# A change to a kernel

A Trainium2 kernel in raw Bass. Each change is traced through the code before it is run; then its result is given, and at the end why.

## The inputs

From the reference program:

~~~python
kernel_name = 'mk_metaformer_d1_conv_nchw256_r2_3d605d'
~~~

The reference program's inputs, by name, type and shape:

~~~text
x: float32 [16, 128, 32, 32]
L0_conv_m1_Win: float32 [2048, 1024]
L0_conv_m1_convw: float32 [1024, 1, 4]
L0_conv_m1_convb: float32 [1024]
L0_conv_m1_Wx: float32 [68, 1024]
L0_conv_m1_Wdt: float32 [1024, 64]
L0_conv_m1_bdt: float32 [1024]
L0_conv_m1_Alog: float32 [1024, 2]
L0_conv_m1_D: float32 [1024]
L0_conv_m1_Wout: float32 [1024, 1024]
L0_conv_m2_Win: float32 [2048, 1024]
L0_conv_m2_convw: float32 [1024, 1, 4]
L0_conv_m2_convb: float32 [1024]
L0_conv_m2_Wx: float32 [68, 1024]
L0_conv_m2_Wdt: float32 [1024, 64]
L0_conv_m2_bdt: float32 [1024]
L0_conv_m2_Alog: float32 [1024, 2]
L0_conv_m2_D: float32 [1024]
L0_conv_m2_Wout: float32 [1024, 1024]
L0_conv_ln1_g: float32 [1024]
L0_conv_ln1_b: float32 [1024]
L0_conv_ln2_g: float32 [1024]
L0_conv_ln2_b: float32 [1024]
L0_conv_W_mid: float32 [128, 128]
L0_conv_W_spa: float32 [1024, 1024]
L0_conv_b_spa: float32 [1024]
L0_conv_W_res: float32 [128, 128]
L0_ffn_W_gat: float32 [128, 16]
L0_ffn_att_src: float32 [4, 4]
L0_ffn_att_dst: float32 [4, 4]
L0_ffn_b_gat: float32 [16]
L0_ffn_ln_gamma: float32 [16]
L0_ffn_ln_beta: float32 [16]
L0_ffn_W1: float32 [4, 128, 256]
L0_ffn_b1: float32 [4, 256]
L0_ffn_W2: float32 [4, 256, 128]
L0_ffn_b2: float32 [4, 128]
L0_ffn_edge_index: int32 [2, 524288]
~~~

## The kernel

This version passes the check below. Parts that the changes do not touch are left out, as marked.

~~~python
from contextlib import ExitStack
import concourse.bass as bass
from concourse import mybir
ALU = mybir.AluOpType
ACT = mybir.ActivationFunctionType
AX = mybir.AxisListType
F32 = mybir.dt.float32
BF16 = mybir.dt.bfloat16
I32 = mybir.dt.int32
P = 128
LOG_P = 7
B, C, S = 16, 128, 1024
NT = B * C
KC = S // P
DTR, NST, DCONV = 64, 2, 4
XD = DTR + 2 * NST
QW = 512
NQ = NT // QW
HALF = S // QW
M = B * S
LOG_M = 14
NE = 524288
BINS = M // P
HEADS, EXP = 4, 4
H16 = HEADS * EXP
FH = 2
D2 = 256
BIG = 1e30
LOG_E, LOG_F = 19, 12
KF = 1 << LOG_F
KEY_BIAS = 1 << 30
KEY_DST = 15
KEY_EDGE = 1 << 14
LAST_KEY = 0x60000000
KEY_LAST = 14
NO_KEY = 0x70000000
UP, BOTH, FLIP, TURN = range(4)
TB = 8
# ... lines 39 to 44 stand in the diff
OUTS = SUMS + HEADS
class Chain:
    def __init__(self, eng, sem, base=0):
        self.eng, self.sem, self.base, self.n = eng, sem, base, 0
    def mark(self, ins):
        self.n += 1
        ins.then_inc(self.sem, 1)
        return self.n
    def wait(self, mark):
        self.eng.wait_ge(self.sem, self.base + mark)
    def __call__(self, ins, wait_apart=None):
        self.n += 1
        ins.then_inc(self.sem, 1)
        if wait_apart:
            wait_apart(self.eng, (self.sem, self.base + self.n))
        else:
            self.eng.wait_ge(self.sem, self.base + self.n)
    def end(self, per):
        assert self.n == per, (self.n, per)
def sort_plan():
    plan = []
    for k in range(1, LOG_E + 1):
        if k >= LOG_F:
            plan.append((FLIP, LOG_F - 1, k - LOG_F))
        if k > LOG_F:
            plan.append((TURN, LOG_F - 1, 0))
            plan += [(UP, LOG_F - 1, b) for b in range(k - LOG_F - 1, -1, -1)]
            plan += [(UP, LOG_F - 1 if b < LOG_F - 1 else b - 1, b) for b in range(LOG_F - 1, LOG_P - 1, -1)]
            plan.append((TURN, LOG_F - 1, 0))
        for b in range((LOG_P if k > LOG_F else k) - 1, -1, -1):
            plan.append((BOTH, k, b) if k < LOG_F else (UP, LOG_F - 1 if b < LOG_F - 1 else b - 1, b))
    return plan
def sides(keys, s, b, half):
    r = 1 << b
    if s > b:
        at = keys.rearrange("p (n s m b r) -> p n s m b r", s=2, m=1 << (s - b - 1), b=2, r=r)
        return [at[:, :, half, :, x, :] for x in range(2)]
    at = keys.rearrange("p (b s r) -> p b s r", b=2, s=2)
    return [at[:, x, half, :] for x in range(2)]
NI = 2 * NQ
NJ = KC * NI
SCAN_AT = 9
OUT_AT = 18
UNITS = 6
SEARCH = KC * (NI - 1) + 4
TOK_AT = KC * NI + 2
DIRECT = B - 4
STEPS = TOK_AT + B + 2
PRE_TICKS = 5
TICKS = 3
PACKETS = 7
TURN_LAG = (0, 2, 4)
WIN, WOUT = 3, 4
PAIRS = 9
FIRST_LAST = (2 * PAIRS + 1) * FR
PADS = -(-FIRST_LAST // P)
NQ_ALL = B * S // QW
SLOTS = 7
AHEAD = 8
CH = QW // P
def image_end(n):
    return KC * (n // 4) + OUT_AT + (KC * (n % 4) + KC - 1) // UNITS
def sort_places(plan):
    stages, groups = {}, {}
    tick, turn, last = 0, 0, None
    def place(n):
        return (n // PRE_TICKS - B, n % PRE_TICKS) if n < B * PRE_TICKS else divmod(n - B * PRE_TICKS, TICKS)
    for n, (kind, _, _) in enumerate(plan):
        if kind == TURN:
            t, q = last
            first = PACKETS * (t + 1) + TURN_LAG[min(q, TICKS - 1)]
            for g in range(KF // QW):
                groups[divmod(first + g, PACKETS)] = (turn, g)
            turn += 1
# ... lines 119 to 130 left out
def program(nc, a, stop=99):
# ... lines 132 to 139 left out
    with ctx:
# ... lines 141 to 145 left out
        sorted_d, first_d, len_d, sums_d, r_d, sz_d, xt_d, v_d, tab_d = (
            scr[k] for k in ("sorted", "first", "len", "sums", "r", "sz", "xt", "v", "tab"))
        s_passed = sem("s_passed")
        def wait_apart(eng, *waits):
            for sem_, n in waits:
                eng.wait_ge(sem_, n)
            eng.sem_inc(s_passed, 1)
# ... lines 153 to 158 left out
        rounds_i = sb("rounds_i", [1, 1], I32)
# ... lines 160 to 177 left out
        with ExitStack() as st, nc.Block() as block:
# ... lines 179 to 329 left out
            len_max = last_keys[0:1, 5 * P:5 * P + 1]
            slots_i = last_keys[0:1, 6 * P:6 * P + 1].bitcast(I32)
# ... lines 332 to 344 left out
            def _(sp):
# ... lines 346 to 433 left out
                for t in range(STEPS):
# ... lines 435 to 487 left out
                    if t == SEARCH - 1:
# ... lines 489 to 491 left out
                        sp.dma_start(sorted_d[0:NE, :].rearrange("(p c) o -> p (c o)", p=P),
                                     last_keys.bitcast(I32)).then_inc(s_stored, 16)
                        sp.wait_ge(s_const, 3)
                        for n in range(PADS):
                            sp.dma_start(sorted_d[NE + n * P:NE + (n + 1) * P, :].rearrange("(o c) x -> o (c x)", o=1),
# ... lines 497 to 522 left out
            def _(g):
# ... lines 524 to 536 left out
                for x in range(3):
                    if x == 2:
                        g.wait_ge(s_rowi, 2)
                    g.indirect_dma_start(row_of[x].bitcast(I32), None,
                                         sorted_d[0:NE, :].rearrange("(r c) o -> r (c o)", c=KF),
# ... lines 542 to 571 left out
            def _(t_):
                def turn(place):
# ... lines 574 to 688 left out
                for t in range(STEPS):
# ... lines 690 to 696 left out
                    turn((t, 0))
# ... lines 698 to 701 left out
                    turn((t, 1))
# ... lines 703 to 709 left out
                    turn((t, 2))
# ... lines 711 to 717 left out
                    turn((t, 3))
                    if t < NJ:
                        in_part(t, 1, 0)
                    turn((t, 4))
                    if t < NJ:
                        in_part(t, 1, 1)
                    turn((t, 5))
# ... lines 725 to 733 left out
                    turn((t, 6))
# ... lines 735 to 906 left out
            def _(v):
# ... lines 908 to 1004 left out
                def norm_second(n):
# ... lines 1006 to 1009 left out
                    v.tensor_scalar(sn, out_ps[:, 2 * (n % 2):2 * (n % 2) + 2].rearrange("p h n -> p (h n)"),
                                    mv[:, n % 2, 0:1], rstd[:, 0:1], ALU.subtract, ALU.mult).then_inc(s_ls, 1)
# ... lines 1012 to 1020 left out
                def rows_before(y):
                    ck(v.tensor_scalar(row_of[y], row_of[y], bounds[:, y:y + 1], None, ALU.is_lt))
                    ck(v.tensor_reduce(n_in[:, y:y + 1], row_of[y], AX.X, ALU.add))
# ... lines 1024 to 1054 left out
                for n in range(8):
                    op = v.tensor_scalar(bit_i[:, n:n + 1], gray_i[:], n, 1, ALU.logical_shift_right, ALU.bitwise_and)
# ... lines 1057 to 1065 left out
                                   ALU.bitwise_or))
                statistics(0)
                statistics(1)
                src_i, dst_i = raw
                first = keys[0][:]
                high = keys[1][:].bitcast(I32)
                v.wait_ge(s_edges, 32)
                ck(v.tensor_scalar(first, src_i, 0.0, float(M), ALU.is_lt, ALU.mult))
                v.tensor_scalar(high, dst_i, LOG_M, None, ALU.logical_shift_right)
                ck(v.tensor_tensor(first, src_i, first, ALU.add))
                v.tensor_scalar(dst_i, dst_i, M - 1, None, ALU.bitwise_and)
                ck(v.tensor_scalar(high, high, 1.0, None, ALU.min))
                ck(v.scalar_tensor_tensor(out=dst_i, in0=high, scalar=float(M), in1=dst_i, op0=ALU.mult, op1=ALU.max))
                v.scalar_tensor_tensor(out=high, in0=first, scalar=float(M - 1), in1=high, op0=ALU.is_ge, op1=ALU.max)
                ck(v.tensor_scalar(src_i, first, float(M - 1), 0.0, ALU.min, ALU.max))
                ck(v.tensor_scalar(first.bitcast(I32), dst_i, KEY_DST, KEY_BIAS | KEY_EDGE, ALU.logical_shift_left,
                                   ALU.bitwise_or))
                ck(v.tensor_tensor(first.bitcast(I32), first.bitcast(I32), src_i, ALU.bitwise_or))
                ck(v.tensor_scalar(dst_i, dst_i, KEY_LAST, LAST_KEY, ALU.logical_shift_left, ALU.bitwise_or))
                v.copy_predicated(first, high, dst_i.bitcast(F32)).then_inc(s_keys, 1)
                v.wait_ge(s_keys, 1)
                for b in range(B):
                    for q in range(PRE_TICKS):
                        tick((b - B, q))
                        if q == 1:
                            statistics(b + 2)
                v.wait_ge(s_small, 160)
                v.wait_ge(s_rate, 2)
                bounds = bin_key[:].bitcast(F32)
                for t in range(STEPS):
                    norms((t, 0))
                    conv(t)
                    norms((t, 1))
                    tick((t, 0))
                    table_rows(t - TOK_AT - 2)
                    tokens_first(t - TOK_AT)
                    scan(t - SCAN_AT - 1)
                    tokens_second(t - TOK_AT)
                    norms((t, 2))
                    tick((t, 1))
                    norms((t, 3))
                    step_size(t - SCAN_AT)
                    tick((t, 2))
                    norms((t, 4))
                    if t == SEARCH:
                        v.wait_ge(s_first, 32)
                        for y in range(3):
                            op = v.tensor_scalar(before[:, y], firsts, bounds[:, y:y + 1], None, ALU.is_lt)
                        ck(op)
                        ck(v.tensor_reduce(n_rows[:], before, AX.X, ALU.add))
                        ck(v.tensor_scalar(row_f[:], n_rows[:], -1.0, 0.0, ALU.add, ALU.max))
                        v.tensor_copy(row_i[:], row_f[:]).then_inc(s_rowi, 1)
                    if t == SEARCH + 2:
                        v.wait_ge(s_rows, 32)
                        rows_before(0)
                        v.sem_inc(s_rowi, 1)
                        rows_before(1)
                    if t == SEARCH + 3:
                        v.wait_ge(s_rows, 48)
                        rows_before(2)
                        ck(v.scalar_tensor_tensor(out=ends_f[:], in0=row_f[:], scalar=float(KF), in1=n_in[:],
                                                  op0=ALU.mult, op1=ALU.add))
                        v.sem_inc(s_len, 1)
                        v.tensor_copy(row_pos[:], ends_f[:, 0:1])
                        ck(v.tensor_copy(b_pos[:], ends_f[:, 1:2]))
                        v.tensor_copy(key_at[:], row_pos[:])
                        v.tensor_copy(b_at[:], b_pos[:])
                    if t == SEARCH + 6:
                        v.wait_ge(s_lend, 32)
                        ends = len_row.rearrange("x o p -> x (o p)")
                        v.tensor_tensor(len_f[:, 0], ends[:, 1:P + 1], ends[:, 0:P], ALU.subtract)
# ... lines 1137 to 1147 stand in the diff
                            op = v.tensor_tensor(w_att[:, n].rearrange("p h e -> p (h e)"), w_row[:, 0:H16], att[:, n, :],
                                                 ALU.mult)
                        ck(op)
                        v.tensor_reduce(w_row[:, H16:ROW].rearrange("p (n h) -> p n h", n=2), w_att, AX.X,
                                        ALU.add).then_inc(s_wt, 1)
        ys = sb("ys", [P, SLOTS, EXP, QW], F32)
        y_d = scr["y"]
        n_last = sb("n_last", [P, BINS], F32)
        dst_n = sb("dst_n", [P, BINS, HEADS], F32)
        row_last = sb("row_last", [P, ROW], F32)
        s_gc = sem("s_gc")
        s_key = sem("s_key")
        s_last = sem("s_last")
        s_idx = sem("s_idx")
        s_got = [sem("s_got0"), sem("s_got1")]
        s_mch = sem("s_mch")
        s_fall = sem("s_fall")
        s_fell = sem("s_fell")
        s_w = sem("s_w")
        s_packed = sem("s_packed")
        s_block = sem("s_block")
        s_app = sem("s_app")
        s_free = sem("s_free")
        s_turned = sem("s_turned")
        s_copied = sem("s_copied")
        s_under = sem("s_under")
        s_mw = sem("s_mw")
        s_hid = sem("s_hid")
        s_gelu = sem("s_gelu")
        s_yp = sem("s_yp")
        s_yc = sem("s_yc")
        s_yst = [sem(f"s_yst{n}") for n in range(SLOTS)]
        with ExitStack() as st, nc.Block() as block:
            F1 = FR + 1
            edge_k = sb("edge_k", [P, FR], I32, st)
            merge_k = [sb(f"merge_k{n}", [P, FR], F32, st) for n in range(2)]
            back = sb("back", [P, FR], F32, st)
            lo_cap = sb("lo_cap", [P, 1], F32, st)
            sum_at = sb("sum_at", [P, 1], F32, st)
            sum_cap = sb("sum_cap", [P, 1], F32, st)
            bin_f = sb("bin_f", [P, 1], F32, st)
            node_i = sb("node_i", [P, FR], I32, st)
            loop_k = sb("loop_k", [P, FR], I32, st)
            edge_i = sb("edge_i", [P, FR], I32, st)
            n_edge = sb("n_edge", [P, 1], F32, st)
            next_lo = sb("next_lo", [P, 1], F32, st)
            lo_at = sb("lo_at", [P, 2, 1], F32, st)
            out_at = sb("out_at", [P, 2, 1], I32, st)
            b_first = sb("b_first", [P, FIRST_LAST], I32, st)
            b_k = sb("b_k", [P, 2, FR], I32, st)
            b_node = sb("b_node", [P, BINS], I32, st)
            same = sb("same", [P, BINS // 8, FR], F32, st)
            n_same = sb("n_same", [P, BINS], F32, st)
            src_at = sb("src_at", [P, 2, FR], I32, st)
            is_edge = sb("is_edge", [P, 2, FR], F32, st)
            is_loop = sb("is_loop", [P, FR], F32, st)
            got = sb("got", [P, 2, FR, ROW], F32, st)
            by_value = sb("by_value", [P, ROW, FR], F32, st)
            hold0 = sb("hold0", [P, HEADS, F1], F32, st)
            hold1 = sb("hold1", [P, HEADS, F1], F32, st)
            a_dst = sb("a_dst", [P, HEADS, F1], F32, st)
            sink = sb("sink", [P, HEADS, F1], F32, st)
            logit = sb("logit", [P, HEADS, F1], F32, st)
            peak = sb("peak", [P, HEADS, F1], F32, st)
            fall = sb("fall", [P, HEADS, FR], F32, st)
            under = sb("under", [P, HEADS, FR], F32, st)
            keep_ps = ps("keep_ps", [P, 3 * QW], F32, st)
            keep = keep_ps[:, 0:SUMS * F1].rearrange("p (h e f) -> p h e f", h=HEADS, e=EXP + 1)
            add = sb("add", [P, HEADS, EXP + 1, F1], F32, st)
            run = sb("run", [P, OUTS, F1], F32, st)
            dist_f = sb("dist_f", [P, FR], F32, st)
            dist = sb("dist", [P, FR], I32, st)
            moved = sb("moved", [P, FR], I32, st)
            hop_ps = ps("hop_ps", [P, QW], I32, st)
            hop = hop_ps[:, 0:LOG_FR * FR].rearrange("p (b f) -> p b f", f=FR)
            b_mark = hop_ps[:, LOG_FR * FR:QW]
            one_f = sb("one_f", [P, FR], F32, st)
            sums = sb("sums", [P, 2, FR, OUTS], F32, st)
            w1 = sb("w1", [P, EXP, D2], F32, st)
            w2 = sb("w2", [P, EXP, FH, P], F32, st)
            b1 = sb("b1", [P, EXP, FH], F32, st)
            b2 = sb("b2", [1, EXP, P], F32, st)
            hid = sb("hid", [P, 2, FH, QW], F32, st)
            hid_ps = ps("hid_ps", [P, FH, QW], F32, st)
            y_ps = ps("y_ps", [P, 2, QW], F32, st)
            add_r = add[:].rearrange("p h e f -> p (h e) f")
            keep_r = keep.rearrange("p h e f -> p (h e) f")
# ... lines 1235 to 1241 stand in the diff
                sp.dma_start(w2[:], a["W2"].rearrange("e (f p) d -> p e f d", p=P)).then_inc(s_mw, 16)
                with nc.allow_non_contiguous_dma(reason="small parameters, one to a partition"):
                    sp.dma_start(b1[:], a["b1"].rearrange("e (f p) -> p e f", p=P)).then_inc(s_mw, 16)
                sp.dma_start(b2[:], a["b2"].rearrange("(o e) d -> o e d", o=1)).then_inc(s_mw, 16)
                with nc.allow_non_contiguous_dma(reason="four columns of the table"):
                    sp.dma_start(dst_n[:], tab_d[:, H16 + HEADS:ROW].rearrange("(p n) h -> p n h", p=P)).then_inc(s_mw, 16)
                sp.dma_start(row_last[:], tab_d[M - 1:M, :].partition_broadcast(P)
                             .rearrange("p o n -> p (o n)")).then_inc(s_mw, 16)
                for g in range(NQ_ALL - SLOTS):
                    sp.wait_ge(s_yc, EXP * (g + 1))
                    sp.dma_start(y_d[g], ys[:, g % SLOTS].rearrange("p e n -> p (e n)")).then_inc(s_yst[g % SLOTS], 16)
                for n in range(SLOTS):
                    sp.wait_ge(s_yst[n], 16 * len(range(n, NQ_ALL - SLOTS, SLOTS)))
                sp.wait_ge(s_mw, 96)
                for used in first_sems:
                    sp.sem_clear(used)
            @block.tensor
            def _(t):
                def hidden(n):
                    if n < NQ_ALL * EXP:
                        g, e = divmod(n, EXP)
                        if n:
                            t.wait_ge(s_gelu, n)
                        for f in range(FH):
                            last = t.matmul(hid_ps[:, f], w1[:, e, f * P:(f + 1) * P],
                                            tokens[:, g * QW:(g + 1) * QW], start=True, stop=True)
                        last.then_inc(s_hid, 1)
                t.wait_ge(s_mw, 96)
                hidden(0)
                for n in range(NQ_ALL * EXP):
                    e = n % EXP
                    hidden(n + 1)
                    if n >= 2:
                        t.wait_ge(s_yc, n - 1)
                    t.matmul(y_ps[:, n % 2], ident[0:1, 0:1].to_broadcast([1, P]),
                             b2[:, e, :].unsqueeze(1).to_broadcast([1, QW // P, P]), start=True, stop=False)
                    t.wait_ge(s_gelu, n + 1)
                    for c in range(QW // P):
                        for f in range(FH):
                            last = t.matmul(y_ps[:, n % 2, c * P:(c + 1) * P], hid[:, n % 2, f, c * P:(c + 1) * P],
                                            w2[:, e, f, :], start=False,
                                            stop=(c == QW // P - 1 and f == FH - 1))
                    last.then_inc(s_yp, 1)
            @block.gpsimd
            def _(g):
                g.iota(back[:], pattern=[[-1, FR]], base=FR - 1, channel_multiplier=0,
                       allow_small_or_imprecise_dtypes=True)
                g.iota(bin_f[:], pattern=[[0, 1]], base=0, channel_multiplier=P,
                       allow_small_or_imprecise_dtypes=True)
                g.iota(lo_cap[:], pattern=[[0, 1]], base=P, channel_multiplier=P,
                       allow_small_or_imprecise_dtypes=True)
                g.iota(sum_cap[:], pattern=[[0, 1]], base=TR - FR, channel_multiplier=TR,
                       allow_small_or_imprecise_dtypes=True).then_inc(s_gc, 1)
                def load_keys():
                    g.indirect_dma_start(edge_k[:], None, sorted_d[:, :],
                                         bass.IndirectOffsetOnAxis(ap=key_at[:, 0:1], axis=0)).then_inc(s_key, 16)
                def load_first_last():
                    g.indirect_dma_start(b_first[:], None, sorted_d[:, :],
                                         bass.IndirectOffsetOnAxis(ap=b_at[:, 0:1], axis=0)).then_inc(s_last, 16)
# ... lines 1301 to 1308 stand in the diff
                def append(y):
                    g.indirect_dma_start(sums_d[:, :], bass.IndirectOffsetOnAxis(ap=out_at[:, y, 0:1], axis=0),
                                         sums[:, y].rearrange("p f x -> p (f x)"), None).then_inc(s_app, 16)
                load_keys()
                load_first_last()
                g.iota(b_node[:], pattern=[[1, BINS]], base=0, channel_multiplier=BINS)
                g.memset(n_last[:], 0.0)
                g.memset(hold0[:], 0.0)
# ... lines 1317 to 1322 stand in the diff
                g.memset(sums[:, 0], 0.0).then_inc(s_gc, 1)
                g.sem_inc(s_free, 1)
                def pair(first):
                    for y in range(2):
                        g.wait_ge(s_idx, 1)
                        g.sem_clear(s_idx)
# ... lines 1329 to 1335 stand in the diff
                for _ in range(PAIRS):
                    pair(True)
                n = rounds(g)
                with g.Fori(0, n):
                    pair(False)
                g.wait_ge(s_block, 1)
                append(1)
# ... lines 1343 to 1349 stand in the diff
                    ck(v.tensor_scalar(loop_k[:], node_i[:], KEY_DST, KEY_BIAS, ALU.logical_shift_left,
                                       ALU.bitwise_or))
                    ck(v.tensor_tensor(loop_k[:], loop_k[:], node_i[:], ALU.bitwise_or))
                    ck(v.scalar_tensor_tensor(out=merge_k[0][:], in0=edge_k[:].bitcast(F32),
                                              scalar=bin_key[:, 3:4].bitcast(F32), in1=loop_k[:].bitcast(F32),
                                              op0=ALU.min, op1=ALU.min))
                    for n, b in enumerate(range(LOG_FR - 1, -1, -1)):
                        old, new = (merge_k[(n + x) % 2][:].rearrange("p (m b r) -> p m b r", b=2, r=1 << b)
                                    for x in range(2))
                        v.tensor_tensor(new[:, :, 0], old[:, :, 0], old[:, :, 1], ALU.min)
                        ck(v.tensor_tensor(new[:, :, 1], old[:, :, 0], old[:, :, 1], ALU.max))
# ... lines 1361 to 1369 stand in the diff
                        ck(v.tensor_scalar(b_pos[:], b_pos[:], float(last_on), float(NE), ALU.add, ALU.min))
                        ck(v.tensor_copy(b_at[:], b_pos[:]))
                    v.sem_inc(s_idx, 1)
                def count(ck, keys):
                    part = BINS // 8
                    key = keys.bitcast(F32).unsqueeze(1).to_broadcast([P, part, FR])
                    for n in range(0, BINS, part):
                        mark = b_mark[:, n:n + part].bitcast(F32).unsqueeze(2).to_broadcast([P, part, FR])
                        ck(v.tensor_tensor(same[:], key, mark, ALU.is_equal))
                        ck(v.tensor_reduce(n_same[:, n:n + part], same[:], AX.X, ALU.add))
# ... lines 1380 to 1392 stand in the diff
                    for b in range(LOG_FR):
                        d = 1 << b
                        ck(v.tensor_scalar(hop[:, b], dist[:], b, 1, ALU.logical_shift_right, ALU.bitwise_and))
                        if b + 1 < LOG_FR:
                            ck(v.tensor_tensor(moved[:], dist[:], hop[:, b], ALU.mult), wait_apart)
                            ck(v.tensor_tensor(dist[:], dist[:], moved[:], ALU.subtract), wait_apart)
                            ck(v.tensor_tensor(dist[:, 0:FR - d], dist[:, 0:FR - d], moved[:, d:FR], ALU.add))
                    v.wait_ge(s_turned, 1)
                    v.sem_clear(s_turned)
                    ck(v.tensor_tensor(hold1[:, :, 1:F1], row[:, H16 + HEADS:ROW], spread(is_loop[:], HEADS), ALU.mult))
                    ck(v.tensor_tensor_scan(flat(a_dst), flat(hold0), flat(hold1), 0.0, ALU.mult, ALU.add))
                    ck(v.tensor_tensor(logit[:, :, 1:F1], row[:, H16:H16 + HEADS], a_dst[:, :, 1:F1], ALU.add))
                    ck(v.scalar_tensor_tensor(out=logit[:, :, 1:F1], in0=logit[:, :, 1:F1], scalar=0.2,
                                              in1=logit[:, :, 1:F1], op0=ALU.mult, op1=ALU.max))
                    ck(v.tensor_tensor_scan(flat(peak), flat(sink), flat(logit), 0.0, ALU.add, ALU.max))
                    v.tensor_tensor(under[:], logit[:, :, 1:F1], peak[:, :, 1:F1], ALU.subtract).then_inc(s_under, 1)
                    ck(v.tensor_tensor(fall[:], peak[:, :, 0:FR], peak[:, :, 1:F1], ALU.subtract))
                    v.scalar_tensor_tensor(out=fall[:], in0=fall[:], scalar=0.0, in1=sink[:, :, 1:F1], op0=ALU.min,
                                           op1=ALU.add).then_inc(s_fall, 1)
                    v.wait_ge(s_w, 1)
                    v.sem_clear(s_w)
                    ck(v.tensor_tensor(add[:, :, 0:EXP, 1:F1], row[:, 0:H16].rearrange("p (h e) f -> p h e f", e=EXP),
                                    add[:, :, EXP:EXP + 1, 1:F1].to_broadcast([P, HEADS, EXP, FR]), ALU.mult))
                    v.wait_ge(s_fell, 1)
                    v.sem_clear(s_fell)
                    v.wait_ge(s_free, 1)
                    v.sem_clear(s_free)
                    v.tensor_copy(run[:, SUMS:OUTS, 0:FR], peak[:, :, 0:FR])
                    ck(v.tensor_tensor_scan(run[:, 0:SUMS].rearrange("p x f -> p (x f)"), keep_r.rearrange("p x f -> p (x f)"),
                                            add_r.rearrange("p x f -> p (x f)"), 0.0, ALU.mult, ALU.add),
                       wait_apart)
                    for b in range(LOG_FR):
                        d = 1 << b
                        ck(v.copy_predicated(run[:, :, 0:FR - d], hop[:, b, d:FR].unsqueeze(1)
# ... lines 1427 to 1438 stand in the diff
                count(ck, b_first[:, 0:FR])
                v.sem_clear(s_mch)
                def pair(r, first):
# ... lines 1442 to 1454 stand in the diff
                with v.Fori(0, rounds(v)) as i:
                    pair(2 * i + 2 * PAIRS, False)
            @block.scalar
            def _(s):
                def outcome(n):
                    if 0 <= n < NQ_ALL * EXP:
                        g, e = divmod(n, EXP)
                        if g >= SLOTS and not e:
                            s.wait_ge(s_yst[g % SLOTS], 16 * (g // SLOTS))
                        s.wait_ge(s_yp, n + 1)
                        s.activation(ys[:, g % SLOTS, e], y_ps[:, n % 2], ACT.Copy).then_inc(s_yc, 1)
                def expert(n):
                    e = n % EXP
                    s.wait_ge(s_hid, n + 1)
                    if n >= 2:
                        s.wait_ge(s_yp, n - 1)
                    for f in range(FH):
                        op = s.activation(hid[:, n % 2, f], hid_ps[:, f], ACT.Gelu, bias=b1[:, e, f:f + 1])
                    op.then_inc(s_gelu, 1)
# ... lines 1474 to 1483 stand in the diff
                        s.wait_ge(s_under, 1)
                        s.sem_clear(s_under)
                        s.activation(add[:, :, EXP, 1:F1], under[:], ACT.Exp).then_inc(s_w, 1)
                        s.wait_ge(s_fall, 1)
                        s.sem_clear(s_fall)
                        s.activation(keep[:, :, :, 1:F1], fall[:].unsqueeze(2).to_broadcast([P, HEADS, EXP + 1, FR]),
                                     ACT.Exp).then_inc(s_fell, 1)
                        for n in mine[1:3]:
                            expert(n)
                        s.wait_ge(s_packed, 1)
                        s.sem_clear(s_packed)
                        wait_apart(s, (s_app, 16 * (2 * i + y) + 16))
                        s.activation(sums[:, y], run[:, :, 0:FR].rearrange("p x f -> p f x"),
                                     ACT.Copy).then_inc(s_copied, 1)
                        s.wait_ge(s_copied, 1)
                        s.sem_clear(s_copied)
                        s.sem_inc(s_block, 1)
                        s.sem_inc(s_free, 1)
                        for n in mine[3:]:
                            expert(n)
                share = [NQ_ALL * EXP * r // (2 * PAIRS) for r in range(2 * PAIRS + 1)]
                for i in range(PAIRS):
# ... lines 1506 to 1512 stand in the diff
        s_nch = sem("s_nch")
        s_nv = sem("s_nv")
        s_na = sem("s_na")
        s_sums = sem("s_sums")
        s_gt = sem("s_gt")
        s_dv = sem("s_dv")
        s_da = sem("s_da")
        s_mix = sem("s_mix")
        s_fin = sem("s_fin")
        s_ring = [sem(f"s_ring{n}") for n in range(SLOTS + AHEAD)]
        s_xg = [sem(f"s_xg{n}") for n in range(4)]
        s_out = [sem("s_out0"), sem("s_out1")]
        with ExitStack() as st, nc.Block() as block:
            rings = [tok_t[:].rearrange("p b n -> p (b n)")[:, n * EXP * QW:(n + 1) * EXP * QW] for n in range(AHEAD)]
            rings = [ys[:, g % SLOTS].rearrange("p e n -> p (e n)") for g in range(NQ_ALL - SLOTS, NQ_ALL)] + rings
            order = list(range(NQ_ALL - SLOTS, NQ_ALL)) + list(range(NQ_ALL - SLOTS))
            R = len(rings)
            x2g = sb("x2g", [P, 4, QW], F32, st)
            ost = sb("ost", [P, 2, QW], F32, st)
            diag = sb("diag", [P, 4, EXP, P], F32, st)
            g_tok = sb("g_tok", [P, EXP, BINS], F32, st)
            g_ps = ps("g_ps", [P, EXP, BINS], F32, st)
            out_ps = ps("comb_ps", [P, 2, QW], F32, st)
            out = a["out"].rearrange("b c h w -> b c (h w)")
            found = sb("found", [P, BINS, OUTS], F32, st)
            total = found[:, :, 0:SUMS].rearrange("p n (h e) -> p n h e", e=EXP + 1)
            top = found[:, :, SUMS:OUTS]
            many = sb("many", [P, BINS, HEADS], F32, st)
            at_last = sb("at_last", [P, BINS, HEADS], F32, st)
            below, shrink = (diag[:, n:n + 2].rearrange("p x e n -> p x (e n)").rearrange("p x (n h) -> p x n h", h=HEADS)
                             for n in (0, 2))
            of_last = sb("of_last", [P, HEADS, EXP + 1], F32, st)
            more = sb("more", [P, BINS, HEADS, EXP + 1], F32, st)
            agg2 = more[:].rearrange("p n h e -> p (n h e)")[:, 0:BINS * H16].rearrange("p (n x) -> p n x", x=H16)
            gates = sb("gates", [P, BINS, EXP], F32, st)
            by_expert = sb("by_expert", [P, EXP, BINS], F32, st)
            agg = sb("agg", [P, BINS, HEADS, EXP], F32, st)
            rec = sb("rec", [P, BINS, HEADS], F32, st)
            vec = [sb(f"vec{i}", [P, BINS], F32, st) for i in range(3)]
            rank = sb("rank", [P, BINS, EXP], F32, st)
            beats = sb("beats", [P, BINS], F32, st)
            score = sb("score", [P, BINS, EXP], F32, st)
            e_score = sb("e_score", [P, BINS, EXP], F32, st)
            params = sb("params", [P, 3, H16], F32, st)
            agg_f = agg[:].rearrange("p n h e -> p n (h e)")
            wide = [P, BINS, H16]
            @block.sync
            def _(sp):
                sp.dma_start(found[:],
                             sums_d[:, :].rearrange("(p r) x -> p r x", p=P)[:, 1:P + 1, :]).then_inc(s_sums, 16)
                for i, name in enumerate(("b_gat", "ln_gamma", "ln_beta")):
                    sp.dma_start(params[:, i, :], a[name].rearrange("(o n) -> o n", o=1).partition_broadcast(P)
                                 .rearrange("p o n -> p (o n)")).then_inc(s_nw, 16)
                def load_y(q):
                    if q < NQ_ALL:
                        if q >= R:
                            sp.wait_ge(s_mix, CH * (q - R + 1))
                        sp.dma_start(rings[q % R], y_d[order[q]]).then_inc(s_ring[q % R], 16)
                def load_x2(q):
                    if q < NQ_ALL:
                        if q >= 4:
                            sp.wait_ge(s_fin, q - 3)
                        b, h = divmod(order[q], HALF)
                        sp.dma_start(x2g[:, q % 4, :], x2_d[b][:, h * QW:(h + 1) * QW]).then_inc(s_xg[q % 4], 16)
                for q in range(SLOTS, R):
                    load_y(q)
                    if q - SLOTS < 4:
                        load_x2(q - SLOTS)
                for q in range(NQ_ALL):
                    load_y(q + R)
                    sp.wait_ge(s_fin, q + 1)
# ... lines 1584 to 1629 left out
            def _(v):
# ... lines 1631 to 1646 left out
                v.tensor_tensor(below[:, 0], top, many[:], ALU.subtract)
                v.tensor_tensor(below[:, 1], at_last[:], many[:], ALU.subtract).then_inc(s_lead, 1)
# ... lines 1649 to 1663 left out
                ck(v.tensor_reduce(vec[0][:], agg_f, AX.X, ALU.add))
                ck(v.tensor_scalar(vec[0][:], vec[0][:], 1.0 / H16, None, ALU.mult))
                ck(v.tensor_tensor(agg_f, agg_f, spread(vec[0][:], H16), ALU.subtract))
                ck(v.tensor_tensor(agg2, agg_f, agg_f, ALU.mult))
                ck(v.tensor_reduce(vec[0][:], agg2, AX.X, ALU.add))
# ... lines 1669 to 1674 left out
                ck(v.tensor_reduce(score[:], agg[:].rearrange("p n h e -> p n e h"), AX.X, ALU.add))
# ... lines 1676 to 1684 left out
                ck(v.tensor_reduce(vec[0][:], score[:], AX.X, ALU.max))
                ck(v.tensor_tensor(rank[:], score[:], spread(vec[0][:], EXP), ALU.subtract))
# ... lines 1687 to 1689 left out
                ck(v.tensor_reduce(vec[0][:], gates[:], AX.X, ALU.add))
# ... lines 1691 to 1712 left out
SCRATCH = (("sorted", (NE + PADS * P, 1), I32), ("first", (P, 1), F32), ("len", (3, P), F32),
# ... lines 1714 to 1747 left out
~~~

## The check

Each version is built for the chip and then run in the instruction-level simulator with its race detector on. The run must end, and the outputs must be finite and agree with the reference within bounds. A version can fail by a data race, a semaphore race, a deadlock, NaN or inf, wrong values, a read of memory that it has not written, or a refusal by the build. The simulator fills memory that was never written with NaN and refuses most reads of bytes that still belong to an earlier tile.

## Change 1, to the kernel above

~~~diff
--- before.py
+++ after.py
@@ -39,6 +39,9 @@
 FR = 64
 LOG_FR = 6
 LOG_2FR = 7
+FD = 48
+LOG_GROUP = 5
+THIRD = 21846
 ROW = H16 + 2 * HEADS
 TR = 256
 SUMS = HEADS * (EXP + 1)
@@ -1137,11 +1140,12 @@
                         ck(v.tensor_tensor(len_f[:, 1], ends[:, 2 * P:3 * P], ends[:, P:2 * P], ALU.subtract))
                         ck(v.tensor_scalar(len_f[:, 1], len_f[:, 1], float(-P), None, ALU.add))
                         ck(v.tensor_reduce(len_max, len_f.rearrange("x o p -> x (o p)"), AX.X, ALU.max))
-                        ck(v.tensor_scalar(slots_i, len_max, float(P + 1 + 2 * FR - 1), None, ALU.add))
-                        ck(v.tensor_scalar(slots_i, slots_i, LOG_2FR, None, ALU.logical_shift_right))
-                        ck(v.tensor_copy(len_max, slots_i))
-                        ck(v.tensor_scalar(rounds_i[:], len_max, float(PAIRS + 1), float(PAIRS), ALU.max,
-                                           ALU.subtract))
+                        ck(v.tensor_scalar(len_max, len_max, float(2 * FD - 1 + P + 1 - 2 * FR * PAIRS), float(2 * FD),
+                                           ALU.add, ALU.max))
+                        ck(v.tensor_copy(slots_i, len_max))
+                        ck(v.tensor_scalar(slots_i, slots_i, LOG_GROUP, None, ALU.logical_shift_right))
+                        ck(v.tensor_scalar(slots_i, slots_i, THIRD, None, ALU.mult))
+                        ck(v.tensor_scalar(rounds_i[:], slots_i, 16, None, ALU.logical_shift_right))
                         v.sem_inc(s_rnd, 1)
                         v.wait_ge(s_tw, 48)
                         for n in range(2):
@@ -1235,7 +1239,7 @@
             def flat(x):
                 return x[:].rearrange("p h f -> p (h f)")
             def rounds(eng):
-                return eng.value_load(rounds_i[0:1, 0:1], min_val=1, max_val=((NE + P + 2 * FR) >> LOG_2FR) - PAIRS)
+                return eng.value_load(rounds_i[0:1, 0:1], min_val=1, max_val=(NE + P + 2 * FD) // (2 * FD))
             @block.sync
             def _(sp):
                 sp.dma_start(w1[:], a["W1"].rearrange("e d f -> d e f")).then_inc(s_mw, 16)
@@ -1301,8 +1305,8 @@
                 def load_last(y):
                     g.indirect_dma_start(b_k[:, y], None, sorted_d[:, :],
                                          bass.IndirectOffsetOnAxis(ap=b_at[:, 0:1], axis=0)).then_inc(s_last, 16)
-                def gather(y):
-                    for t in range(FR):
+                def gather(y, n):
+                    for t in range(n):
                         g.indirect_dma_start(got[:, y, t, :], None, tab_d[:, :],
                                              bass.IndirectOffsetOnAxis(ap=src_at[:, y, t:t + 1], axis=0))\
                             .then_inc(s_got[y], 16)
@@ -1317,6 +1321,9 @@
                 g.memset(a_dst[:], 0.0)
                 g.memset(sink[:], -BIG)
                 g.memset(peak[:], 0.0)
+                g.memset(logit[:], 0.0)
+                g.memset(add[:], 0.0)
+                g.memset(hold1[:], 0.0)
                 g.memset(one_f[:], 1.0)
                 g.memset(run[:], 0.0)
                 g.memset(sums[:, 1], 0.0).then_inc(s_block, 1)
@@ -1329,7 +1336,7 @@
                         load_keys()
                         if not first:
                             load_last(1 - y)
-                        gather(y)
+                        gather(y, FR if first else FD)
                         g.wait_ge(s_block, 1)
                         g.sem_clear(s_block)
                         append(1 - y)
@@ -1343,7 +1350,7 @@
                 wait_apart(g, (s_app, 32 * n + 32 * PAIRS + 16))
             @block.vector
             def _(v):
-                def merge(ck, r, y, last_on):
+                def merge(ck, r, y, last_on, n):
                     v.wait_ge(s_key, 16 * r + 16)
                     v.tensor_copy(lo_at[:, y], next_lo[:])
                     ck(v.tensor_scalar(node_i[:], back[:], next_lo[:, 0:1], lo_cap[:, 0:1], ALU.add, ALU.min))
@@ -1361,9 +1368,11 @@
                     merged = merge_k[LOG_FR % 2][:].bitcast(I32)
                     v.tensor_scalar(src_at[:, y], merged, M - 1, None, ALU.bitwise_and)
                     ck(v.tensor_scalar(edge_i[:], merged, LOG_M, 1, ALU.logical_shift_right, ALU.bitwise_and))
-                    ck(v.tensor_copy(is_edge[:, y], edge_i[:]))
-                    ck(v.tensor_reduce(n_edge[:], is_edge[:, y], AX.X, ALU.add))
-                    v.tensor_scalar(next_lo[:], next_lo[:], n_edge[:, 0:1], float(FR), ALU.subtract, ALU.add)
+                    if n < FR:
+                        v.memset(is_edge[:, y, n:FR], 1.0)
+                    ck(v.tensor_copy(is_edge[:, y, 0:n], edge_i[:, 0:n]))
+                    ck(v.tensor_reduce(n_edge[:], is_edge[:, y, 0:n], AX.X, ALU.add))
+                    v.tensor_scalar(next_lo[:], next_lo[:], n_edge[:, 0:1], float(n), ALU.subtract, ALU.add)
                     ck(v.tensor_tensor(row_pos[:], row_pos[:], n_edge[:], ALU.add))
                     ck(v.tensor_copy(key_at[:], row_pos[:]))
                     if last_on:
@@ -1380,13 +1389,10 @@
                     ck(v.tensor_tensor(n_last[:], n_last[:], n_same[:], ALU.add))
                 def spread(x, n):
                     return x.unsqueeze(1).to_broadcast([P, n, FR])
-                def compute(ck, y):
+                def compute(ck, y, n):
                     row = by_value[:]
                     v.tensor_scalar(is_loop[:], is_edge[:, y], -1.0, 1.0, ALU.mult, ALU.add)
                     v.tensor_copy(hold0[:, :, 1:F1], spread(is_edge[:, y], HEADS))
-                    v.tensor_copy(logit[:, :, 0:1], peak[:, :, FR:F1])
-                    v.tensor_copy(add_r[:, :, 0:1], run[:, 0:SUMS, FR:F1])
-                    v.tensor_copy(hold1[:, :, 0:1], a_dst[:, :, FR:F1])
                     ck(v.tensor_tensor_scan(dist_f[:], one_f[:], is_edge[:, y], 0.0, ALU.mult, ALU.add))
                     v.tensor_scalar(sink[:, :, 1:F1], spread(is_loop[:], HEADS), -BIG, None, ALU.mult)
                     ck(v.tensor_tensor(dist[:], dist_f[:], is_loop[:], ALU.mult))
@@ -1427,12 +1433,15 @@
                                              .to_broadcast([P, OUTS, FR - d]), run[:, :, d:FR]), wait_apart)
                     ck(v.tensor_scalar(out_at[:, y], lo_at[:, y], bin_f[:, 0:1], sum_cap[:, 0:1], ALU.add, ALU.min))
                     v.sem_inc(s_packed, 1)
+                    v.tensor_copy(logit[:, :, 0:1], peak[:, :, n:n + 1])
+                    v.tensor_copy(add_r[:, :, 0:1], run[:, 0:SUMS, n:n + 1])
+                    ck(v.tensor_copy(hold1[:, :, 0:1], a_dst[:, :, n:n + 1]))
                 v.memset(keep_ps[:], 0.0)
                 v.wait_ge(s_gc, 1)
                 ck = Chain(v, s_mch)
                 v.tensor_copy(out_at[:, 1], sum_cap[:])
                 ck(v.tensor_copy(next_lo[:], bin_f[:]))
-                merge(ck, 0, 0, 0)
+                merge(ck, 0, 0, 0, FR)
                 v.wait_ge(s_last, 16)
                 v.wait_ge(s_gc, 2)
                 ck(v.tensor_scalar(b_mark, b_node[:], KEY_LAST, LAST_KEY, ALU.logical_shift_left, ALU.bitwise_or))
@@ -1442,13 +1451,14 @@
                     ck = Chain(v, s_mch)
                     for y in range(2):
                         if first:
-                            merge(ck, r + y + 1, 1 - y, FIRST_LAST if r + y + 1 == 2 * PAIRS else 0)
+                            turn = r + y + 1 == 2 * PAIRS
+                            merge(ck, r + y + 1, 1 - y, FIRST_LAST if turn else 0, FD if turn else FR)
                             count(ck, b_first[:, (r + y + 1) * FR:(r + y + 2) * FR])
                         else:
                             v.wait_ge(s_last, 16 * (r + y + 1) - 16 * (2 * PAIRS - 1))
-                            merge(ck, r + y + 1, 1 - y, FR)
+                            merge(ck, r + y + 1, 1 - y, FR, FD)
                             count(ck, b_k[:, 1 - y])
-                        compute(ck, y)
+                        compute(ck, y, FR if first else FD)
                     v.sem_clear(s_mch)
                 for i in range(PAIRS):
                     pair(2 * i, True)
@@ -1474,10 +1484,10 @@
                     outcome(n - 1)
                 s.wait_ge(s_mw, 96)
                 s.wait_ge(s_gc, 2)
-                def pair(i, work=()):
+                def pair(i, work=(), got_before=0):
                     for y in range(2):
                         mine = list(work[y]) if work else []
-                        wait_apart(s, (s_got[y], 16 * FR * i + 16 * FR))
+                        wait_apart(s, (s_got[y], 16 * FR * i + 16 * FR if work else 16 * FD * i + got_before))
                         s.activation(by_value[:], got[:, y].rearrange("p f x -> p x f"), ACT.Copy).then_inc(s_turned, 1)
                         for n in mine[0:1]:
                             expert(n)
@@ -1506,7 +1516,7 @@
                     pair(i, [range(share[r], share[r + 1]) for r in (2 * i, 2 * i + 1)])
                 outcome(NQ_ALL * EXP - 1)
                 with s.Fori(0, rounds(s)) as i:
-                    pair(i + PAIRS)
+                    pair(i + PAIRS, (), 16 * FR * PAIRS + 16 * FD - 16 * FD * PAIRS)
         stage.close()
         s_nw = sem("s_nw")
         s_lead = sem("s_lead")
~~~

### Trace

1. The diff, in order.
   - Constants: `FD = 48`, `LOG_GROUP = 5`, `THIRD = 21846`.
   - Round count: new arithmetic on `len_max`, `slots_i` and `rounds_i`, with a new `max_val`.
   - `gather(y, n)` gathers n columns into `got[:, y]`, which changes the increments on `s_got[y]`.
   - New GpSimd memsets of `logit`, `add` and `hold1`.
   - `merge` gains a parameter `n`, which limits `is_edge`, `n_edge` and the step of `next_lo`.
   - `compute` gains `n`. The three carry copies move from its start to its end and read column `n`.
   - The call sites pass `FR` or `FD`. The scalar wait on `s_got` gets a new offset.

2. Round count. The first operation forms max(len - 928, 96), since 95 + 129 - 1152 = -928. At 96, the shift by 5 gives 3, 3·21846 = 65538, and the shift by 16 gives 1. At 3200, 100·21846 = 2184600, and the shift gives 33 = floor(3200/96). The Trainium skill's VectorE page makes integer arithmetic exact below 2^24, and this product is. At x = 16384 the product is near 3.6e8, where fp32 rounding is at most 16; the fraction for x = 3k+2 stays under 1, and for x = 3k the margin 2x/3 exceeds the rounding. The division holds. How the builder encodes the integer immediate `THIRD` is not shown.

3. Does `s_got` agree? The first 9 pairs add 16·64 = 1024 per side, 9216 in total. Loop trip 0 adds 768, reaching 9984. Scalar waits for `768*(0+9) + 9216 + 768 - 6912` = 9984. Trip 10 waits for 9984 + 7680 = 17664, equal to the producer's count. `work` is a non-empty list in the first pairs, so they keep the old expression. These waits match.

4. Columns 48 to 63 of `got` in the loop: who wrote them? The unrolled pairs gathered all 64 columns of both halves, and scalar waited for them. The later full copy therefore reads old finite rows. `src_at` is written in full by each merge. No unwritten SBUF bytes are read here.

5. Initial carries. The three memsets precede the `sums[:, 0]` memset that raises `s_gc` to 2, and both vector and scalar wait for 2. Previously the carries came from zeroed `peak`, `run` and `a_dst`, so column 0 has the same value. The memsets need no space.

6. Moved carries. The `run` carry is now read after compaction. Can compaction overwrite column n? With n = 64, the writes stop at `FR - d`, at most column 62. With n = 48 the intended mask makes columns 48 and above edges, so `dist` and `hop` are zero there and a predicate for target 48, taken from 48 + d, is zero. The scalar copy only reads `run`, and its next write to `add` starts at column 1 behind `s_under`. The final `ck` waits for the third copy, and the next scans follow. This movement is sound if `is_edge` is masked as intended.

7. Which `n` does `merge` really use? Its signature is `def merge(ck, r, y, last_on, n)`, and its body has `for n, b in enumerate(range(LOG_FR - 1, -1, -1)):`. With `LOG_FR = 6`, the pairs are (0,5), (1,4), (2,3), (3,2), (4,1), (5,0). The loop rebinds the parameter, and the name is 5 after it. The new lines come later:
   - `if n < FR: v.memset(is_edge[:, y, n:FR], 1.0)` writes columns 5 to 63.
   - `is_edge[:, y, 0:n]` copies five flags, and `n_edge` sums five.
   - `next_lo` advances by 5 minus the edges among them.
   Could an omitted line restore n? The gap between the merge network and `merged = ...` appears as diff context: the hunk at 1343 ends with the max, and the next hunk begins with `merged`. Python lines between are not printed in either, but the names they could set are not known; nothing printed rebinds n.

8. First trip. `merge(ck, 0, 0, 0, FR)` selects 64 sorted entries but marks only the first five truly. Columns 5 to 63 count as edges although `src_at` still names their sources, and some may be loops. `row_pos` advances by at most 5, yet `compute(ck, 0, FR)` carries column 64, after all 64 items. The next block starts at item 5 and accumulates items 5 to 63 again. Sums in the carry are therefore wrong from the first block.

9. Middle and last trips. The last unrolled merge, passed FD, also advances by 5, and so do all loop merges. Assuming a load of 4096 edges and 128 nodes per partition (524288/128), rounds would be floor((4096-928)/96) = 33. Blocks computed would be 18 + 66 = 84, covering 84·5 = 420 merged items. At about 33 items per node, `next_lo` would move about 13 nodes. Intended coverage would be 1152 + 66·48 = 4320 items.

10. What reaches `sums_d`? A block writes 64 rows starting at local row lo, so ordinary blocks reach roughly row 13 + 63 = 76. The initial append from `sum_cap` writes rows 192 to 255. The later reader is `sums_d[:, :]....[:, 1:P + 1, :]`, rows 1 to 128 of every partition. Rows from the high seventies to 128 have no writer in the printed code. By the check, never-written memory holds NaN, so the load of `found` reads NaN from `sums_d`. If the scratch had been initialised out of sight, the repeated accumulation of step 8 would still make the values wrong.

11. Does something stop the run earlier? Semaphore counts do not depend on the rebound n: every merge raises `s_idx` once, gathers use their own n, and append and last-key counts match the round count. Pointers advance less than intended, so they stay within their ranges. Exponent arguments remain nonpositive, `under` against a running maximum and `fall` by its minimum with 0, so no overflow appears in the block loop.

12. Weighing. The certain fault on every schedule is the rebinding of `n` in `merge`, which leaves a step of 5. It first corrupts finite sums, but the run continues. The first detectable consequence is expected when `found` loads rows nobody wrote: NaN on the way to the output. Classing it as an unwritten read, or finite wrong values if scratch is initialised, are the nearest alternatives. The forecast is a failure by NaN.

Verdict before the run: it produces NaN or inf (chance of passing: 3 in 100).

### Result

The version produced NaN or inf.

~~~text
NonfiniteError: scratch_sums has 165672 nan elements, 42.132568359375%
~~~

## Trying a fix

Step 7 found it, and step 10 its effect. The 165672 NaN elements of `scratch_sums`, 42.13 percent of 128·128·24, are 6903 rows, about 54 per partition. `merge` must keep its `n` through the network; no other printed helper rebinds its parameter.

~~~diff
--- before.py
+++ after.py
@@ -1361,6 +1361,6 @@
                                               scalar=bin_key[:, 3:4].bitcast(F32), in1=loop_k[:].bitcast(F32),
                                               op0=ALU.min, op1=ALU.min))
-                    for n, b in enumerate(range(LOG_FR - 1, -1, -1)):
-                        old, new = (merge_k[(n + x) % 2][:].rearrange("p (m b r) -> p m b r", b=2, r=1 << b)
+                    for step, b in enumerate(range(LOG_FR - 1, -1, -1)):
+                        old, new = (merge_k[(step + x) % 2][:].rearrange("p (m b r) -> p m b r", b=2, r=1 << b)
                                     for x in range(2))
                         v.tensor_tensor(new[:, :, 0], old[:, :, 0], old[:, :, 1], ALU.min)
~~~

With `step` as the network's counter, `n` stays 64 or 48, so flags, `n_edge`, `next_lo` and the carry column agree, and rows 1 to 128 get written. Instructions, counts and space do not grow. The risk is a fault hidden so far: the integer immediate `THIRD`, the stale columns from 48 on, or the moved carries. The recount finds these consistent, so a pass is likely. Chance of passing: 88 in 100.

The patched version passed the check.

The run confirms that keeping `n` through the merge network lets this input pass the simulator; the patched version was not run on a chip. The patch cures the fault and gives up nothing of the change: `FD`, the shorter gathers, the new round count and the moved carries all stay. The encoding of the immediate `THIRD` and the moved carries passed with the rest; no run tested either alone.

## Why change 1 failed

The rule that decides the case is Python's own: a `for` target is an ordinary local name of the function, so it replaces a parameter of the same name and keeps its last value after the loop.

In the passing kernel before the change, the same loop also assigned `n`, but the later lines used `FR` and no parameter had that name.

A chip would be harmed too: by the code, rows stay unwritten and items from column 5 on are accumulated again. There the rows would hold old DRAM contents, so NaN itself is not certain (not run).

The trace in hindsight. The forecast was right, by the real cause. Steps 7 and 10 decided it and hold in that: `n` is 5 after the loop, and the estimate of row 76 is close to the roughly 74 written rows per partition that the message leaves. One false step, 7: "Python lines between are not printed in either". The kernel listing prints the lines from the `loop_k` shift to the network's `ALU.max`, and what stands in the diff after them begins with `merged = ...`; no line is missing, so the code itself closed the doubt about an omitted rebinding. Step 7 also says that "the hunk at 1343 ends with the max"; that hunk ends with the `node_i` line and its `ALU.min`. The result settles the doubt of steps 10 and 12: the missing rows of the scratch were not initialised to finite values. Step 9's 33 rounds rest on an assumed load of 4096 edges, which no message gives.

To carry over. When a change adds a parameter to a Python function that emits a kernel, check every loop variable in the body for the same name, and evaluate the parameter at each later use with the loop's last value.
